# A change to a kernel

A Trainium2 kernel in raw Bass. Each change is traced through the code before it is run; then its result is given, and at the end why.

## The inputs

From the reference program:

~~~python
kernel_name = 'mk_seq_postln_d1_jaxref_r4_0c7530'
_drawn_inputs = setup_inputs
def setup_inputs(seed: int=0):
    np.random.seed(seed)
    _w = jnp.asarray
    def _L0_attn_setup():
        import jax, jax.numpy as jnp
        import numpy as np
        B, T, D = (1, 1024, 256)
        H, KD, VD = (16, 64, 64)
        MIN_THETA, MAX_THETA = (1.0, 10000.0)
        def _sin_cos(t, d, dtype):
            half = d // 2
            p = jnp.arange(half, dtype=dtype) / (half - 1)
            thetas = MIN_THETA * (MAX_THETA / MIN_THETA) ** p
            pos = jnp.arange(t, dtype=dtype)[:, None] / thetas[None, :]
            return (jnp.sin(pos), jnp.cos(pos))
        def _rope(x, sin, cos):
            d = x.shape[-1] // 2
            x_hi, x_lo = (x[..., :d], x[..., d:])
            y_lo = x_lo * cos + x_hi * sin
            y_hi = x_hi * cos - x_lo * sin
            return jnp.concatenate([y_lo, y_hi], axis=-1)
        key = jax.random.key(seed)
        k0, k1, k2 = jax.random.split(key, 3)
        x = jax.random.normal(k0, (B, T, D), dtype=jnp.float32)
        W_in = jax.random.normal(k1, ((2 * KD + VD) * H, D), dtype=jnp.float32) * 0.02
        b_in = jnp.zeros(((2 * KD + VD) * H,), dtype=jnp.float32)
        W_out = jax.random.normal(k2, (D, H * VD), dtype=jnp.float32) * 0.02
        b_out = jnp.zeros((D,), dtype=jnp.float32)
        return {'x': x, 'W_in': W_in, 'b_in': b_in, 'W_out': W_out, 'b_out': b_out}
    _L0_attn_in = _L0_attn_setup()
    def _L0_ffn_setup():
        import jax, jax.numpy as jnp
        import numpy as np
        N_EXPERTS = 16
        TOP_K = int(N_EXPERTS * 0.2)
        EPS = 1e-12
        key = jax.random.key(seed)
        ks = jax.random.split(key, 6)
        B, T, D, H, E = (4, 256, 256, 512, N_EXPERTS)
        x = jax.random.normal(ks[0], (B, T, D), dtype=jnp.float32)
        gate = jax.random.normal(ks[1], (D, E), dtype=jnp.float32)
        W1 = jax.random.normal(ks[2], (E, D, H), dtype=jnp.float32) * (1.0 / np.sqrt(D))
        b1 = jax.random.normal(ks[3], (E, H), dtype=jnp.float32) * 0.02
        W2 = jax.random.normal(ks[4], (E, H, D), dtype=jnp.float32) * (1.0 / np.sqrt(H))
        b2 = jax.random.normal(ks[5], (E, D), dtype=jnp.float32) * 0.02
        return {'x': x, 'gate': gate, 'W1': W1, 'b1': b1, 'W2': W2, 'b2': b2}
    _L0_ffn_in = _L0_ffn_setup()
    _d = {'L0_attn_x': _L0_attn_in['x'], 'L0_attn_W_in': _L0_attn_in['W_in'], 'L0_attn_b_in': _L0_attn_in['b_in'], 'L0_attn_W_out': _L0_attn_in['W_out'], 'L0_attn_b_out': _L0_attn_in['b_out'], 'L0_ffn_gate': _L0_ffn_in['gate'], 'L0_ffn_W1': _L0_ffn_in['W1'], 'L0_ffn_b1': _L0_ffn_in['b1'], 'L0_ffn_W2': _L0_ffn_in['W2'], 'L0_ffn_b2': _L0_ffn_in['b2']}
    _x0 = _d['L0_attn_x']
    _d['L0_attn_x'] = jax.random.normal(jax.random.fold_in(jax.random.key(seed), 1), (4, 1024, 256), dtype=_x0.dtype)
    del _x0
    return _d
def setup_inputs(seed=0):
    import zlib
    import numpy as np
    out = dict(_drawn_inputs(seed))
    spreads = {'L0_attn_b_in': (0.0, 0.1), 'L0_attn_b_out': (0.0, 0.1)}
    factors = {'L0_ffn_b1': 5.124, 'L0_ffn_b2': 3.541}
    for name, (base, spread) in spreads.items():
        noise = np.random.default_rng([zlib.crc32(name.encode()), seed]).standard_normal(out[name].shape)
        drawn = base * np.exp(spread * noise) if base else spread * noise
        out[name] = jnp.asarray(drawn.astype(out[name].dtype))
    for name, factor in factors.items():
        out[name] = (out[name] * factor).astype(out[name].dtype)
    return out
~~~

## The kernel

This version passes the check below. Parts that the changes do not touch are left out, as marked.

~~~python
from contextlib import ExitStack
import numpy as np
import concourse.bass as bass
from concourse import mybir
ALU = mybir.AluOpType
ACT = mybir.ActivationFunctionType
AX_X = mybir.AxisListType.X
F32 = mybir.dt.float32
F32R = mybir.dt.float32r
BF16 = mybir.dt.bfloat16
F16 = mybir.dt.float16
I32 = mybir.dt.int32
U32 = mybir.dt.uint32
P = 128
B, T, D = 4, 1024, 256
H, HD = 16, 64
HALF = HD // 2
NTOK = B * T
TILES = NTOK // P
TB = T // P
DK = D // P
PAIRS = H // 2
STEPS = B * PAIRS
MASKED = -1.0e30
EPS = 1e-5
# ... lines 26 to 34 left out
M5.0+ r2++ G1- r3++ z0 M5.1+ o1- M6.0+ R0 M6.1+ R1 M7.0+ R2 R3 G0 z1 M7.1+ o2- M8.0+ M8.1+ M9.0+ o3- M9.1+ M10.0+
# ... lines 36 to 52 left out
def root_guess(engine, link, variance, value, root, factor):
    link(engine.tensor_scalar(value, variance, EPS, None, ALU.add))
    link(engine.tensor_copy(factor, value.bitcast(I32)))
    link(engine.tensor_scalar(root.bitcast(I32), factor, -0.5, float(0x5F3759DF), ALU.mult, ALU.add))
def root_step(engine, link, value, root, factor):
    link(engine.tensor_tensor(factor, root, root, ALU.mult))
    link(engine.tensor_tensor(factor, factor, value, ALU.mult))
    link(engine.tensor_scalar(factor, factor, -0.5, 1.5, ALU.mult, ALU.add))
    link(engine.tensor_tensor(root, root, factor, ALU.mult))
def token_rows(S, t):
    return (S["x1a"] if t < 2 * TB else S["x1b"])[:, t % (2 * TB), :]
# ... lines 64 to 68 left out
def query_unit(u):
# ... lines 70 to 72 left out
    first = 384 if blk == 4 else 512
    return (blk, 0, first, False) if u % 2 == 0 else (blk, first, (blk + 1) * P - first, True)
ZEROS_FROM, ZERO_PIECES = 12, 11
ZERO_TILES = (TILES + 1) // ZERO_PIECES
# ... lines 77 to 81 left out
def misc_before(event, turn):
    i = [e for e, _ in MISC].index(event)
# ... lines 84 to 91 left out
def attention_phase(nc, A, dram, shared):
# ... lines 93 to 96 left out
    with ExitStack() as ctx:
        def sb(name, shape, dt):
            return ctx.enter_context(nc.sbuf_tensor(name, shape, dt))
        def sem(name):
            return ctx.enter_context(nc.semaphore(name))
        x1 = shared["x1b"]
# ... lines 103 to 125 left out
        bias = sb("bias", [P, 3, PAIRS], F32)
# ... lines 127 to 130 left out
        mv = sb("mv", [P, TB, 2], F32)
        ln = [sb(f"ln_{i}", [P, TB], F32) for i in range(4)]
        mrow = [sb(f"mrow{c}", [8, P], F32R) for c in range(2)]
        b_ps = ctx.enter_context(nc.psum_tensor("b_ps", [P, 2, 512], F32))
        a_ps = ctx.enter_context(nc.psum_tensor("a_ps", [P, 2, 512], F32))
        y_ps = ctx.enter_context(nc.psum_tensor("y_ps", [P, 512], F32))
        g_ps = ctx.enter_context(nc.psum_tensor("g_ps", [P, 2, 512], F32))
        t_ps = ctx.enter_context(nc.psum_tensor("t_ps", [P, 512], F32))
# ... lines 139 to 199 left out
        def turns(turn, order, last=None, end=None):
            for it in range(-2, STEPS + 1):
                turn(it, it % 4, last if last and it == STEPS else end if end and it == STEPS - 1 else order)
# ... lines 203 to 205 left out
        block = ctx.enter_context(nc.Block())
        @block.sync
        def _(sp):
# ... lines 209 to 221 left out
            for half in range(2):
                for qk in range(2):
                    for hh in range(2):
                        src = b_in[qk * 1024:(qk + 1) * 1024].rearrange("(n h f d) -> f h d n", h=2, f=2, d=HALF)[half, hh]
                        o = 32 * (2 * qk + hh)
                        sp.dma_start(bias[o:o + 32, half, :], src,
                                     allow_slow_non_contiguous=True).then_inc(m["bias_in"], 16)
            sp.dma_start(bias[:, 2, :], b_in[2048:3072].rearrange("(n r) -> r n", r=P),
                         allow_slow_non_contiguous=True).then_inc(m["bias_in"], 16)
            for c, t in enumerate((yT, inv)):
# ... lines 232 to 239 left out
            for i, (what, p) in enumerate(W_UNITS):
# ... lines 241 to 256 left out
            def part(rows, c):
                return rows[..., 512 * c:512 * c + 512]
            def put_halves(n, s, c):
# ... lines 260 to 264 left out
                for a, t in enumerate((hi, lo)):
# ... lines 266 to 289 left out
            def put_zeros(i, first, end):
                rows = dram[f"sum{i}"].rearrange("(t p) d -> p t d", p=P)[:, first:end, :]
                sp.dma_start(rows, zeros.broadcast_to([P, end - first, D])).then_inc(shared["sums_in"], 16)
            def put_tile(b, i):
                rows = x1[:, b % 2 * TB + i, :]
                sp.wait_ge(m["normed"], TB * b + i + 1)
                sp.dma_start(xn[b][:, i, :], rows).then_inc(m["x_st"], 16)
                sp.dma_start(first_sum[:, TB * b + i, :], rows).then_inc(m["x_st"], 16)
            def move_tile(b, place, i):
                rows = x1[:, b % 2 * TB + i, :]
                if place == LN_STORE and b < B - 2:
                    put_tile(b, i)
                if place == LN_STORE + 1 and b < B - 2:
                    sp.wait_ge(m["x_st"], 32 * (TB * b + i + 1))
                    sp.dma_start(rows, xv[b + 2][:, i, :]).then_inc(m["x_back"], 16)
            def turn(it, place):
                for i, (e, ahead) in enumerate(SP_ORDER):
# ... lines 307 to 314 left out
                    elif kind == "S":
# ... lines 316 to 349 left out
            put_zeros(0, TILES, TILES + 1)
# ... lines 351 to 358 left out
        def _(pool):
# ... lines 360 to 372 left out
            def link(ins):
                links[0] += 1
                ins.then_inc(m["ln_chain"], 1)
                pool.wait_ge(m["ln_chain"], links[0])
            def roots(b, j):
                value, root, factor, shift = (part[:] for part in ln)
                if j == 0:
                    pool.wait_ge(m["ln_mean"], b + 1)
                    root_guess(nc.gpsimd, link, mv[:, :, 1], value, root, factor)
                else:
                    root_step(nc.gpsimd, link, value, root, factor)
                if j == 3:
                    link(nc.gpsimd.tensor_scalar(factor, mv[:, :, 0], -1.0, None, ALU.mult))
                    nc.gpsimd.tensor_tensor(shift, factor, root, ALU.mult).then_inc(m["ln_ready"], 1)
            def turn(it, phase, order):
                for e, ahead in order:
# ... lines 389 to 392 left out
                    half, cs = q % 2, slice(512 * (q // 2), 512 * (q // 2) + 512)
                    if kind == "p":
                        rows = it % PAIRS - 2
                        if not 0 <= rows < 4:
# ... lines 397 to 400 left out
                        last = it - 1 if rows == 0 else it - 2
                        pool.wait_ge(m["o_done"], 4 * last + rows + 1)
                        two = x1[:, it // PAIRS % 2 * TB + 2 * rows:it // PAIRS % 2 * TB + 2 * rows + 2, :]
                        nc.gpsimd.tensor_tensor(two, two, bout[:].rearrange("p (a d) -> p a d", a=1).broadcast_to([P, 2, D]),
                                                ALU.add).then_inc(m["biased"], 1)
# ... lines 406 to 408 left out
                    elif kind == "a":
# ... lines 410 to 413 left out
                        nc.gpsimd.tensor_tensor(roped[:], rot[:, 0, :], rot[:, 1, :],
                                                ALU.subtract if half else ALU.add).then_inc(m["added"], 1)
# ... lines 416 to 427 left out
                    elif kind == "K":
# ... lines 429 to 435 left out
                        if q == 5:
                            wait_for(pool, m["d_fill"], 2 * n, n - 1)
                            sums, old = acc[:, 1], probs(4)
                        else:
                            pool.wait_ge(m["sum_p"], P_SUMS * n + q - 5)
                            sums = old = acc[:, 1, :, 512 - w:512]
                        nc.gpsimd.tensor_tensor(sums, old, probs(q), ALU.add).then_inc(m["sum_p"], 1)
            turns(turn, POOL_ORDER)
        @block.tensor
        def _(pe):
            pe.wait_ge(m["consts"], 5)
            def transposes(u, blocks):
# ... lines 448 to 451 left out
                for i, block_ in enumerate(blocks):
                    ins = nc.tensor.transpose(setup_bank(u)[:, i * P:(i + 1) * P], block_, ident[:])
                ins.then_inc(m["setup_tr"], 1)
            def x_transposes(first, end):
                for u in range(first, end):
# ... lines 457 to 459 left out
            def late_transposes():
                x_transposes(EARLY - NW, NX)
                pe.wait_ge(m["wo_in"], 16)
                for i, (r, c) in enumerate(WO_UNITS):
# ... lines 464 to 467 left out
            for u, (what, p) in enumerate(W_UNITS):
# ... lines 469 to 489 left out
            def query_scores(s, h, u):
                blk, k0, w, _ = query_unit(u)
# ... lines 492 to 494 left out
            def key_scores(s, h, k):
                half, j, w = key_unit(k)
                out, js, qs = b_ps[:, h, 0:w], slice(j * P, j * P + P), slice(512 * half + 512 - w, 512 * half + 512)
# ... lines 498 to 512 left out
            def turn(it, phase, order):
                for e, ahead in order:
# ... lines 515 to 538 left out
                    elif kind == "F":
                        first = isinstance(n, int) and n < 2
                        if q == 0:
                            wait_for(pe, m["v_taken"], 2 * n, n - 1)
                            if not first:
# ... lines 544 to 546 left out
                        if q < 2 and not first:
                            pe.wait_ge(x_ld[q], 16 * (n // PAIRS + 1))
                        if q == 2 and s == 0 and not first:
# ... lines 550 to 640 left out
        def _(act):
            def high_halves(first, end):
                for u in range(first, end):
# ... lines 644 to 650 left out
            def finish_high_halves():
                high_halves(EARLY, NW + NX)
                for i, (r, c) in enumerate(WO_UNITS):
# ... lines 654 to 658 left out
            def turn(it, phase, order):
                for e, ahead in order:
# ... lines 661 to 707 left out
                    elif kind == "y":
# ... lines 709 to 714 left out
                        nc.scalar.activation(row, row, ACT.Identity, bias=ln[3][:, i:i + 1], scale=ln[1][:, i:i + 1])\
# ... lines 716 to 738 left out
        def _(dve):
            def low_halves(first, end):
                for u in range(first, end):
# ... lines 742 to 748 left out
            def v_bias(p):
                if p == 0:
                    dve.wait_ge(m["wo_ev"], 4)
                    nc.vector.tensor_scalar(vo[:], woT[:, 0, :], bias[:, 2, 0:1], None, ALU.mult)\
                        .then_inc(m["vo_done"], 1)
                else:
                    dve.wait_ge(m["vo_done"], p)
                    nc.vector.scalar_tensor_tensor(out=vo[:], in0=woT[:, p, :], scalar=bias[:, 2, p:p + 1], in1=vo[:],
                                                   op0=ALU.mult, op1=ALU.add).then_inc(m["vo_done"], 1)
            def averages(b, u):
                dve.wait_ge(m["ln_stat"], 4 * b + u + 1)
                for i in (2 * u, 2 * u + 1):
                    ins = nc.vector.bn_aggr(mv[:, i, :], stats[:, i, :])
                return ins
            def moments(b, u):
                dve.wait_ge(m["o_done"], 4 * PAIRS * (b + 1))
                if u == 0:
                    wait_for(dve, m["normed"], TB * b, b - 1)
                for i in (2 * u, 2 * u + 1):
                    ins = nc.vector.bn_stats(stats[:, i, :], x1[:, b % 2 * TB + i, :])
                ins.then_inc(m["ln_stat"], 1)
                if u:
                    averages(b, u - 1)
                if u == 3:
                    averages(b, u).then_inc(m["ln_mean"], 1)
            def turn(it, phase, order):
                for e, ahead in order:
# ... lines 776 to 779 left out
                    if kind == "z":
# ... lines 781 to 783 left out
                        if LN_STATS <= place < LN_STATS + 2:
                            moments(b, 2 * (place - LN_STATS) + q)
                    elif kind == "M":
# ... lines 787 to 790 left out
                        if diagonal:
                            nc.vector.tensor_tensor_reduce(
                                masked[:, h, 0:w], a_ps[:, h, 0:w], causal[:, 512 - w:512], -1.0, -MASKED, ALU.add,
# ... lines 794 to 804 left out
                    elif kind == "r":
# ... lines 806 to 808 left out
                        cs = slice(512 * c, 512 * c + 512)
                        for k, (src, tab) in enumerate(((1, cos), (0, sin)) if half == 0 else ((0, cos), (1, sin))):
                            ins = nc.vector.scalar_tensor_tensor(out=rot[:, k, :], in0=g_ps[:, src, :],
                                                                 scalar=bias[:, src, bass.ds(n % PAIRS, 1)],
                                                                 in1=tab[:, cs], op0=ALU.add, op1=ALU.mult)
# ... lines 814 to 816 left out
                        if n == 2 and q == 0:
                            dve.wait_ge(m["bout_sum"], 1)
                            dve.wait_ge(shared["small_in"], 32)
                            nc.vector.tensor_tensor(bout[:], y_ps[:, 0:D], bout[:], ALU.add).then_inc(m["bout_all"], 1)
                    elif kind == "k":
# ... lines 822 to 825 left out
                        sums = acc[:, 0, :, 512 - w:512]
# ... lines 827 to 829 left out
                        elif q == 1:
                            ins = nc.vector.tensor_tensor(sums, probs(0)[:, :, P:512], probs(1), ALU.add)
                        else:
                            dve.wait_ge(m["sum_d"], D_SUMS * n + q)
                            ins = nc.vector.tensor_tensor(sums, sums, probs(q), ALU.add)
                        ins.then_inc(m["sum_d"], 1)
                    elif kind == "s":
# ... lines 837 to 844 left out
                        sums = acc[:, 1, :, 512 - w:512]
                        nc.vector.tensor_tensor(sums, sums, probs(q), ALU.add).then_inc(m["sum_d"], 1)
                    elif kind == "R":
                        c, i = q // 4, q % 4
                        part = inv[:, c, i * P:(i + 1) * P]
                        if n == STEPS - 1 and c == 1:
                            if i == 0:
                                dve.wait_ge(m["d_fill"], 2 * n + 2)
                            nc.vector.reciprocal(part, b_ps[:, 0, i * P:(i + 1) * P]).then_inc(inv_done[c], 1)
                        else:
                            dve.wait_ge(m["d_taken"], 2 * n + c + 1)
                            nc.vector.reciprocal(part, part).then_inc(inv_done[c], 1)
                    elif kind == "P":
                        dve.wait_ge(inv_done[1], 4 * n + 2 * q + 2)
                        dve.wait_ge(m["y_taken"], 2 * n + 2)
                        cs = slice(2 * P * q, 2 * P * q + 2 * P)
                        nc.vector.tensor_tensor(yT[:, 1, cs], yT[:, 1, cs], inv[:, 1, cs], ALU.mult)\
                            .then_inc(m["g_done"], 1)
                    elif kind == "G":
                        dve.wait_ge(inv_done[q], 4 * (n + 1))
                        dve.wait_ge(m["y_taken"], 2 * n + q + 1)
                        nc.vector.tensor_tensor(yT[:, q, :], yT[:, q, :], inv[:, q, :], ALU.mult)\
                            .then_inc(m["g_done"], 1)
                    elif kind == "o":
                        dve.wait_ge(m["o_fill"], 4 * n + q + 1)
                        wait_for(dve, m["o_done"], 4 * (n - 1) + q + 1, n - 1)
                        dve.wait_ge(m["x_back"], 16 * 2 + 16 * TB * max(n // PAIRS - 1, 0))
                        if n % PAIRS == max(2, q + 1):
                            dve.wait_ge(m["biased"], 4 * (n // PAIRS) + q + 1)
                        first = n // PAIRS % 2 * TB + 2 * q
                        rows = x1[:, first:first + 2, :].rearrange("p t d -> p (t d)")
                        rows_ps = b_ps[:, 1, :] if n == STEPS - 1 and q == 3 else t_ps[:]
                        nc.vector.tensor_tensor(rows, rows_ps, rows, ALU.add).then_inc(m["o_done"], 1)
            low_halves(0, EARLY)
            dve.wait_ge(m["tab_in"], 32)
            dve.wait_ge(m["bias_in"], 16 * 9)
            turns(turn, DVE_ORDER, DVE_LAST, DVE_END)
E_, TOPK, HID = 16, 3, 512
HK = HID // P
XIN = 8
AHEAD = 4
LOAD = 4
LOADS = 8
SUMS = 2
# ... lines 889 to 896 stand in the diff
    src_i, dst_i, etile, ident = (S[k] for k in "src_i dst_i etile ident".split())
    with ExitStack() as ctx:
        def sb(name, shape, dt):
            return ctx.enter_context(nc.sbuf_tensor(name, shape, dt))
        b1row = sb("b1row", [E_, HID], F32)
        tri = sb("tri", [P, P], BF16)
        ones = sb("ones", [P, P], BF16)
        stats = sb("r_stats", [P, TB, 6], F32)
        mv = sb("r_mv", [P, TB, 2], F32)
        r = [sb(f"r_ln_{i}", [P, TB], F32) for i in range(4)]
        HOT = 4
        BATCHES = TOPK * TILES // HOT
        PLACES_HOT = 4
        BLOCKS = TILES // HOT
        LG = 8
        GROUPS = TILES // LG
        GROUP_ORDER = (2, 0, 1, 3)
        UNITS_DONE = (TILES - LG) // 2
        FIRST = GATED // 2
        xtt = sb("xtt", [P, 2, 512], F32)
        prob = sb("gprob", [P, TILES, E_], F32)
        tmp = sb("gtmp", [P, TILES, E_], F32)
        red = sb("red", [P, 2, TILES], F32)
        top = sb("top", [P, TILES, 8], F32)
        topi = sb("topi", [P, TILES, 8], U32)
        topf = sb("topf", [P, TOPK, TILES], F32)
        io16 = sb("io16", [P, E_], F32)
        iot = sb("iot", [P, SLOT_TILES], F32)
        early = sb("early", [P, TOPK + 3, TILES * E_], F32)
        oh = early[:, 0:TOPK, :].rearrange("p k (t e) -> p k t e", e=E_)
        mask = early[:, TOPK, :].rearrange("p (t e) -> p t e", e=E_)
# ... lines 928 to 932 left out
        maskb = sb("gmaskb", [P, TILES, E_], BF16)
        pads = sb("pads", [P, E_, TILES], F32)
# ... lines 935 to 939 left out
        slotf = sb("slotf", [P, TOPK, TILES], F32)
        sloti = sb("sloti", [P, 3, TOPK, TILES], I32)
        row_of = sb("row_of", [P, TOPK * TILES], BF16)
        tile_of = sb("tile_of", [P, TOPK * TILES], BF16)
        part = sb("part", [P, BLOCKS], F32)
        quarter = sb("quarter", [P, HOT], F32)
        minus_row = sb("minus_row", [P, TOPK * TILES], F32)
# ... lines 947 to 953 left out
        tr_ps = ctx.enter_context(nc.psum_tensor("tr_ps", [P, 2, 512], F32))
        lg_ps = ctx.enter_context(nc.psum_tensor("lg_ps", [P, 512], F32))
        b1_ps = ctx.enter_context(nc.psum_tensor("b1_ps", [P, 512], F32))
        pre_ps = ctx.enter_context(nc.psum_tensor("pre_ps", [P, 512], F32))
        all_ps = ctx.enter_context(nc.psum_tensor("all_ps", [P, 512], F32))
        lt_ps = [all_ps, pre_ps]
        lt_sb = [slots, inc]
        bb_ps = ctx.enter_context(nc.psum_tensor("bb_ps", [P, 512], F32))
        x1_in = [ctx.enter_context(nc.semaphore(f"x1_in{b}")) for b in range(2)]
        early_lg = S["early_lg"]
        def logits_of(i):
            return (lg_ps, bb_ps)[i % 2][:].rearrange("p (t e) -> p t e", e=E_)[:, 0:LG, :]
        def tiles_of(i):
            return slice(GROUP_ORDER[i] * LG, GROUP_ORDER[i] * LG + LG)
# ... lines 968 to 970 left out
        m = {k: ctx.enter_context(nc.semaphore(k)) for k in names}
        block = ctx.enter_context(nc.Block())
        def columns(a):
            first = TILES * (a // BLOCKS) + a % BLOCKS
            return slice(first, first + TILES - BLOCKS + 1, BLOCKS)
        @block.sync
        def _(sp):
            xn = dram["xn"][:, E_:E_ + D].rearrange("(b t p) d -> b p t d", b=B, p=P)
            for b in range(2):
                sp.dma_start(S["x1a"][:, b * TB:(b + 1) * TB, :], xn[b]).then_inc(x1_in[b], 16)
# ... lines 981 to 987 left out
            first = dram["sum0"].rearrange("(t p) d -> p t d", p=P)
            sp.dma_start(first[:, 3 * TB:4 * TB, :], S["x1b"][:, TB:2 * TB, :]).then_inc(S["sums_in"], 16)
            sp.wait_ge(m["r_xtr"], UNITS_DONE - FIRST)
            sp.dma_start(S["x1a"][:], A["b2"].rearrange("(a e) d -> a e d", a=1).broadcast_to([P, E_, D]))\
                .then_inc(S["biases_in"], 16)
# ... lines 993 to 996 left out
        def _(pool):
# ... lines 998 to 1004 left out
            for t, pattern, base, mult in ((ioq, [[1, P]], 0, 0), (unused, [[0, SLOT_TILES]], NTOK, 1),
                                           (part, [[P, BLOCKS]], 1, 1), (quarter, [[NTOK // HOT, HOT]], 0, 0)):
                pool.iota(t[:], pattern=pattern, base=base, channel_multiplier=mult,
# ... lines 1008 to 1012 left out
        def _(pe):
# ... lines 1014 to 1037 left out
            UNITS = TILES // 2
            for u in range(FIRST, UNITS):
# ... lines 1040 to 1045 left out
                for i in range(2):
                    for k in range(DK):
                        ins = nc.tensor.transpose(tr_ps[:, u % 2, (2 * i + k) * P:(2 * i + k + 1) * P],
                                                  token_rows(S, GROUP_ORDER[u // 4] * LG + 2 * (u % 4) + i)
# ... lines 1050 to 1081 left out
        def _(act):
# ... lines 1083 to 1094 left out
            def normalize(i):
                row = token_rows(S, TILES - LG + i)
                act.wait_ge(m["r_rs"], 1)
                nc.scalar.activation(row, row, ACT.Identity, bias=r[3][:, i:i + 1], scale=r[1][:, i:i + 1])\
                    .then_inc(m["r_x1"], 1)
            def exponents(g):
                ts = tiles_of(g)
                act.wait_ge(m["r_sub"], g + 1)
                nc.scalar.activation(prob[:, ts], tmp[:, ts], ACT.Exp).then_inc(m["r_exp"], 1)
            for u in range(FIRST, TILES // 2):
                take_transposes(u)
                for i in {7: (0,), 8: (1, 2), 9: (3, 4), 10: (5, 6), 11: (7,)}.get(u, ()):
                    normalize(i)
                if u == UNITS_DONE:
                    act.wait_ge(m["r_x1"], LG)
                    act.dma_start(dram["xn"][:, E_:E_ + D].rearrange("(b t p) d -> b p t d", b=B, p=P)[B - 1], S["x1b"][:, TB:2 * TB, :])\
# ... lines 1111 to 1113 left out
            take_logits(TILES // 4 - 1)
            exponents(GROUPS - 1)
            for a in range(BATCHES):
                s = a % PLACES_HOT
                if a in SHARED:
# ... lines 1119 to 1122 left out
                    nc.scalar.activation(near[:, shared % 2, :], ioq[:], ACT.Square, bias=minus_row[:, last:last + 1])\
# ... lines 1124 to 1127 left out
                nc.scalar.activation(coded[:, s], tile_hot[:, s], ACT.Identity,
                                     scale=part[:, a % BLOCKS:a % BLOCKS + 1]).then_inc(m["r_code"], 1)
                if a in SHARED:
                    act.wait_ge(m["r_near"], shared + 1)
                    nc.scalar.activation(row_hot[:, s, HOT - 1, :], near[:, shared % 2, :], ACT.Relu, scale=-1.0, bias=1.0)\
                        .then_inc(m["r_row_a"], 1)
        @block.vector
        def _(dve):
            chain = [0]
            def link(ins):
                chain[0] += 1
                ins.then_inc(m["r_chain"], 1)
                dve.wait_ge(m["r_chain"], chain[0])
# ... lines 1141 to 1145 left out
            for i in range(LG):
                ins = V.bn_stats(stats[:, i, :], token_rows(S, TILES - LG + i))
            link(ins)
            for i in range(LG):
                ins = V.bn_aggr(mv[:, i, :], stats[:, i, :])
            link(ins)
            value, root, factor, shift = (part_[:] for part_ in r)
            root_guess(V, link, mv[:, :, 1], value, root, factor)
            for _ in range(3):
                root_step(V, link, value, root, factor)
            V.scalar_tensor_tensor(out=shift, in0=mv[:, :, 0], scalar=-1.0, in1=root, op0=ALU.mult,
                                   op1=ALU.mult).then_inc(m["r_rs"], 1)
            def choose(g):
                ts = tiles_of(g)
                kept = GATED if g == 0 else 0
                rows = [early_lg[:, i, :] for i in range(kept)] + [logits_of(g)[:, i, :] for i in range(kept, LG)]
                if kept:
                    dve.wait_ge(S["early_in"], 1)
                    first = slice(ts.start, ts.start + kept)
                    for i in range(kept):
                        ins = V.max(top[:, ts.start + i, :], rows[i])
                    link(ins)
                    V.tensor_tensor(tmp[:, first], early_lg[:], top[:, first, 0:1].broadcast_to([P, kept, E_]), ALU.subtract)
                    for i in range(kept):
                        V.max_index(topi[:, ts.start + i, :], top[:, ts.start + i, :], rows[i])
                dve.wait_ge(m["r_lgt"], 2 * (g + 1) - FIRST // 2)
                for i in range(kept, LG):
                    ins = V.max(top[:, ts.start + i, :], rows[i])
                link(ins)
                rest = slice(ts.start + kept, ts.stop)
                V.tensor_tensor(tmp[:, rest], logits_of(g)[:, kept:LG, :],
                                top[:, rest, 0:1].broadcast_to([P, LG - kept, E_]), ALU.subtract)
                for i in range(kept, LG):
                    ins = V.max_index(topi[:, ts.start + i, :], top[:, ts.start + i, :], rows[i])
                ins.then_inc(m["r_sub"], 1)
                dve.wait_ge(m["r_sub"], g + 1)
                link(V.tensor_copy(topf[:, :, ts], topi[:, ts, 0:TOPK].rearrange("p t k -> p k t")))
                for k in range(TOPK):
                    ins = V.tensor_tensor(oh[:, k, ts], bt(io16[:], LG), bc(topf[:, k, ts], E_), ALU.is_equal)
                link(ins)
                link(V.tensor_tensor(mask[:, ts], oh[:, 0, ts], oh[:, 1, ts], ALU.add))
                V.tensor_tensor(maskb[:, ts], mask[:, ts], oh[:, 2, ts], ALU.add).then_inc(m["r_mask"], 1)
            def weigh(g):
                ts = tiles_of(g)
                some, sums = red[:, 0, ts], red[:, 1, ts]
                dve.wait_ge(m["r_mask"], g + 1)
                dve.wait_ge(m["r_exp"], g + 1)
                link(V.tensor_tensor(tmp[:, ts], prob[:, ts], maskb[:, ts], ALU.mult))
                link(V.tensor_reduce(some, tmp[:, ts], AX_X, ALU.add))
                link(V.reciprocal(sums, some))
                V.tensor_tensor(tmp[:, ts], tmp[:, ts], bc(sums, E_), ALU.mult).then_inc(m["r_gates"], 1)
# ... lines 1197 to 1206 left out
            def begun_experts():
                link(V.tensor_tensor_scan(cnt[:, 3, :], cnt[:, 2, :], pads[:, 0, 0:E_], 0.0, ALU.add, ALU.add))
                link(V.tensor_tensor(cnt[0:E_, 4, :], cnt[0:E_, 3, :], ident[0:E_, 0:E_], ALU.mult))
                link(V.tensor_reduce(cnt[0:E_, 5, 0:1], cnt[0:E_, 4, :], AX_X, ALU.add))
# ... lines 1211 to 1213 left out
            link(V.tensor_reduce(cnt[:, 0, :], all_ps[:].rearrange("p (e t) -> p e t", e=E_), AX_X, ALU.add))
            link(V.tensor_scalar(cnti[:, 0, :], cnt[:, 0, :], float(P - 1), None, ALU.add))
            link(V.tensor_scalar(cnti[:, 1, :], cnti[:, 0, :], 7, None, ALU.logical_shift_right))
            link(V.tensor_copy(cnt[:, 2, :], cnti[:, 1, :]))
            link(V.scalar_tensor_tensor(out=pads[:, 1:E_, 0], in0=cnt[:, 2, 0:E_ - 1], scalar=float(P),
                                        in1=cnt[:, 0, 0:E_ - 1], op0=ALU.mult, op1=ALU.subtract))
            link(V.tensor_tensor_scan(inc, all_ps[:], pads[:].rearrange("p e t -> p (e t)"), 0.0, ALU.add, ALU.add))
            link(V.tensor_tensor(slots, pre_ps[:], inc, ALU.add))
            per_choice = slots.rearrange("p (k e t) -> p k t e", k=1, e=E_).broadcast_to([P, TOPK, TILES, E_])
            link(V.tensor_tensor(oh, oh, per_choice, ALU.mult))
            link(V.tensor_reduce(slotf[:], oh, AX_X, ALU.add))
# ... lines 1225 to 1228 left out
            V.tensor_scalar(minus_row[:], sloti[:, 1].rearrange("p k t -> p (k t)"), -1.0, None, ALU.mult)
            V.tensor_copy(tile_of[:], sloti[:, 2].rearrange("p k t -> p (k t)")).then_inc(m["r_slots"], 1)
            dve.wait_ge(m["r_slots"], 1)
            for a in range(BATCHES):
# ... lines 1233 to 1238 left out
                rows = dve_rows(a)
                by_dve = slice(some.start, some.start + (rows - 1) * BLOCKS + 1, BLOCKS)
                V.tensor_tensor(row_hot[:, s, 0:rows], bt(ioq[:], rows), bc(row_of[:, by_dve], P), ALU.is_equal)\
# ... lines 1242 to 1250 left out
            V.tensor_reduce(value, found.rearrange("p i c -> p c i"), AX_X, ALU.add)
            link(V.scalar_tensor_tensor(out=back, in0=found, scalar=0.5, in1=bc(quarter[:], SLOT_TILES), op0=ALU.is_gt,
                                        op1=ALU.mult))
            V.scalar_tensor_tensor(out=more, in0=value, scalar=0.5, in1=unused[:], op0=ALU.is_lt, op1=ALU.mult)
            link(V.tensor_reduce(which, back.rearrange("p i c -> p c i"), AX_X, ALU.add))
            link(V.scalar_tensor_tensor(out=place, in0=value, scalar=-1.0, in1=which, op0=ALU.add, op1=ALU.add))
            V.tensor_scalar(src_i[:], place, 0.0, None, ALU.max)
            V.scalar_tensor_tensor(out=dst_i[:], in0=place, scalar=0.0, in1=more, op0=ALU.max, op1=ALU.add)
def expert_phase(nc, A, dram, S):
    src_i, dst_i = S["src_i"], S["dst_i"]
    w1, w2, b1T, etile, ident = S["w1"], S["w2"], S["b1T"], S["etile"], S["ident"]
    with ExitStack() as ctx:
        def sb(name, shape, dt):
            return ctx.enter_context(nc.sbuf_tensor(name, shape, dt))
        def psum(name):
            return ctx.enter_context(nc.psum_tensor(name, [P, 2, 512], F32))
        xin = sb("xin", [P, XIN, E_ + D], F32)
        xT = sb("mxT", [P, 2, D], F32)
        w1_now = sb("w1_now", [P, 2, DK, HID], F32)
        hT = sb("hT", [P, 2, HID], F32)
        y = sb("y", [P, 2, D], F32)
        x_ps, h_ps, yo_ps = psum("x_ps"), psum("h_ps"), psum("yo_ps")
        names = "m_xtr m_xT m_w1 m_h m_hT m_y m_biased m_ytaken".split()
        biases = S["x1a"]
        m = {k: ctx.enter_context(nc.semaphore(k)) for k in names}
        xs_ld = [ctx.enter_context(nc.semaphore(f"xs_ld{s}")) for s in range(XIN)]
        ys_st = [ctx.enter_context(nc.semaphore(f"ys_st{s}")) for s in range(2)]
        block = ctx.enter_context(nc.Block())
        LOOPS = SLOT_TILES // XIN - 1
        LAST = XIN * LOOPS
        LEFT = USED_TILES - LAST
        def scattered(s):
            return 16 * ((USED_TILES + 1 - s) // SUMS)
        def done(t):
            return t + 3
        @block.sync
# ... lines 1287 to 1293 stand in the diff
        def _(pool):
            def gather(t):
                pool.indirect_dma_start(
                    out=xin[:, t % XIN, :], out_offset=None, in_=dram["xn"],
                    in_offset=bass.IndirectOffsetOnAxis(ap=src_i[:, t:t + 1], axis=0)).then_inc(xs_ld[t % XIN], 16)
            for t in range(AHEAD):
                gather(t)
            pool.wait_ge(S["sums_in"], 16 * (ZERO_PIECES + 2))
            for t in range(USED_TILES):
                if t + AHEAD < USED_TILES:
                    pool.wait_ge(m["m_xtr"], done(t))
                    gather(t + AHEAD)
                pool.wait_ge(m["m_ytaken"], done(t))
                if t >= SUMS:
                    pool.wait_ge(ys_st[(t - SUMS) % 2], 16 * ((t - SUMS) // 2 + 1))
                pool.indirect_dma_start(
                    out=dram[f"sum{t % SUMS}"], out_offset=bass.IndirectOffsetOnAxis(ap=dst_i[:, t:t + 1], axis=0),
                    in_=y[:, t % 2, :], in_offset=None, compute_op=ALU.add).then_inc(ys_st[t % 2], 16)
            for s in range(2):
                pool.wait_ge(ys_st[s], scattered(s))
        @block.tensor
        def _(pe):
            def expert(t):
                return pe.value_load(etile[0:1, bass.ds(t, 1)], min_val=0, max_val=E_ - 1)
            def turn_x(t, s):
                pe.wait_ge(xs_ld[s], 16 * (t // XIN + 1))
                pe.wait_ge(m["m_xT"], done(t - 2))
                for k in range(DK):
                    ins = nc.tensor.transpose(x_ps[:, s % 2, k * P:(k + 1) * P], xin[:, s, E_ + k * P:E_ + (k + 1) * P],
                                              ident[:])
                ins.then_inc(m["m_xtr"], 1)
# ... lines 1325 to 1360 left out
        def _(act):
# ... lines 1362 to 1365 left out
            def take_y(t, place):
# ... lines 1367 to 1369 left out
                nc.scalar.activation(y[:, s, :], y[:, s, :], ACT.Copy, scale=xin[:, place, bass.ds(e, 1)])\
# ... lines 1371 to 1387 left out
        def _(dve):
# ... lines 1389 to 1393 left out
            def take_hT(t, s):
# ... lines 1395 to 1397 left out
                for c in range(HK):
                    ins = nc.vector.tensor_scalar(hT[:, s, c * P:(c + 1) * P], h_ps[:, s, c * P:(c + 1) * P],
                                                  b1T[:, c, bass.ds(e, 1)], 0.0, ALU.add, ALU.max)
                ins.then_inc(m["m_hT"], 1)
            def add_bias(t, s):
                e = dve.value_load(etile[0:1, bass.ds(t, 1)], min_val=0, max_val=E_ - 1)
                dve.wait_ge(m["m_y"], done(t))
                if not (isinstance(t, int) and t < 2):
                    dve.wait_ge(ys_st[s], 16 * pairs(t))
                nc.vector.tensor_tensor(y[:, s, :], yo_ps[:, s, 0:D],
                                        biases[:, bass.ds(e, 1), :].rearrange("p a d -> p (a d)"), ALU.add)\
                    .then_inc(m["m_biased"], 1)
            def step(t, s, left=XIN):
                if left > 2:
                    fetch_w1(t + 2, s % 2)
                if left > 1:
                    take_hT(t + 1, (s + 1) % 2)
                add_bias(t, s % 2)
            dve.wait_ge(S["biases_in"], 16)
            dve.sem_inc(m["m_hT"], 2)
            dve.sem_inc(m["m_biased"], 2)
            dve.sem_inc(m["m_w1"], 2)
            fetch_w1(0, 0)
            fetch_w1(1, 1)
            take_hT(0, 0)
            for t in range(XIN):
                step(t, t)
            with nc.vector.Fori(1, LOOPS) as it:
                for s in range(XIN):
                    step(it * XIN + s, s)
            for s in range(LEFT):
                step(LAST + s, s, LEFT - s)
def combine_phase(nc, A, dram, S, out):
    HALF_TILES = 2 * TB
    with ExitStack() as ctx:
        def sb(name, shape, dt):
            return ctx.enter_context(nc.sbuf_tensor(name, shape, dt))
# ... lines 1435 to 1443 stand in the diff
        out_v = out.rearrange("b (t p) d -> p (b t) d", p=P)
        def rows(g):
            return slice(LOAD * g, LOAD * (g + 1))
        def sums_of(g):
            return S["x1b"][:, rows(g), :] if g < LOADS // 2 else got0[:, rows(g - LOADS // 2), :]
# ... lines 1449 to 1469 stand in the diff
        @block.gpsimd
        def _(pool):
            for g in range(LOADS):
                pool.wait_ge(S["both_in"][g], 32)
                nc.gpsimd.tensor_tensor(sums_of(g), sums_of(g), got1[:, rows(g), :], ALU.add)\
                    .then_inc(m["c_added"], 1)
        @block.scalar
# ... lines 1477 to 1491 stand in the diff
            V = nc.vector
            def link(ins):
                chain[0] += 1
# ... lines 1495 to 1526 stand in the diff
            return ctx.enter_context(nc.sbuf_tensor(name, shape, dt))
        S = {"vo": sb("vo", [P, D], F32),
             "bout": sb("bout", [P, D], F32), "gate": sb("gate_sb", [P, DK, E_], F32),
             "x1b": sb("x1b", [P, 2 * TB, D], F32), "ident": sb("ident", [P, P], F32),
             "small_in": ctx.enter_context(nc.semaphore("small_in")),
             "sums_in": ctx.enter_context(nc.semaphore("sums_in")),
             "early_lg": sb("early_lg", [P, GATED, E_], F32), "early_in": ctx.enter_context(nc.semaphore("early_in"))}
        attention_phase(nc, A, dram, S)
        S.update(x1a=sb("x1a", [P, 2 * TB, D], F32), src_i=sb("src_i", [P, SLOT_TILES], I32), dst_i=sb("dst_i", [P, SLOT_TILES], I32),
                 etile=sb("etile", [1, SLOT_TILES], I32), biases_in=ctx.enter_context(nc.semaphore("biases_in")))
        S["both_in"] = [ctx.enter_context(nc.semaphore(f"both_in{g}")) for g in range(LOADS)]
        with ExitStack() as inner:
            S["w1"] = inner.enter_context(nc.sbuf_tensor("w1", [P, E_, DK, HID], F32))
            S["w2"] = inner.enter_context(nc.sbuf_tensor("w2", [P, E_, HK, D], F32))
            S["b1T"] = inner.enter_context(nc.sbuf_tensor("b1T", [P, HK, E_], F32))
            routing_phase(nc, A, dram, S)
            expert_phase(nc, A, dram, S)
        combine_phase(nc, A, dram, S, out)
def scratch(nc):
    shapes = {"xsplit": [B, P, 2 * DK * T], "wsplit": [PAIRS + PAIRS // 2, P, 2 * DK * 256], "hilo": [2, 2, P, 2, T], "xn": [NTOK, E_ + D]}
    shapes.update({f"sum{i}": [NTOK + P, D] for i in range(SUMS)})
    return {k: nc.dram_tensor(f"scratch_{k}", v, F32, kind="Internal").ap() for k, v in shapes.items()}
_INS = {'L0_attn_x': 'x', 'L0_attn_W_in': 'W_in', 'L0_attn_b_in': 'b_in', 'L0_attn_W_out': 'W_out',
        'L0_attn_b_out': 'b_out', 'L0_ffn_gate': 'gate', 'L0_ffn_W1': 'W1', 'L0_ffn_b1': 'b1', 'L0_ffn_W2': 'W2',
        'L0_ffn_b2': 'b2'}
def rotary_tables():
    p = np.arange(HALF, dtype=np.float32) / np.float32(HALF - 1)
    thetas = np.float32(10000.0) ** p
    pos = np.arange(T, dtype=np.float32)[:, None] / thetas[None, :]
    scale = np.float32(1.0 / np.sqrt(HD))
    def rows(table):
        return np.ascontiguousarray(np.concatenate([table.T * scale] * 2 + [table.T] * 2, axis=0))
    return rows(np.cos(pos)), rows(np.sin(pos))
# ... lines 1560 to 1575 left out
~~~

## The check

Each version is built for the chip and then run in the instruction-level simulator with its race detector on. The run must end, and the outputs must be finite and agree with the reference within bounds. A version can fail by a data race, a semaphore race, a deadlock, NaN or inf, wrong values, a read of memory that it has not written, or a refusal by the build. The simulator fills memory that was never written with NaN and refuses most reads of bytes that still belong to an earlier tile.

## Change 1, to the kernel above

~~~diff
--- before.py
+++ after.py
@@ -889,8 +889,8 @@
 SLOT_TILES = (NTOK * TOPK + E_ * (P - 1)) // P
 USED_TILES = SLOT_TILES
 SLOT_TILES += -SLOT_TILES % XIN
-PART = 2
-LAST_PART = TILES - LOAD * PART
+PARTS = ((0, 2), (2, 4), (4, 6), (6, 7), (7, 8))
+AHEAD_LOADS = 3
 def routing_phase(nc, A, dram, S):
     bout, gate = S["bout"], S["gate"]
     w1, w2, b1T = S["w1"], S["w2"], S["b1T"]
@@ -1287,7 +1287,9 @@
         def _(sp):
             sums = dram["sum1"].rearrange("(t p) d -> p t d", p=P)
             sp.wait_ge(ys_st[1], scattered(1))
-            sp.dma_start(S["x1b"][:, 0:LOAD, :], sums[:, 0:LOAD, :]).then_inc(S["both_in"][0], 16)
+            for g in range(AHEAD_LOADS):
+                rows = slice(LOAD * g, LOAD * (g + 1))
+                sp.dma_start(S["x1b"][:, rows, :], sums[:, rows, :]).then_inc(S["both_in"][g], 16)
         def pairs(t):
             return t // 2
         @block.gpsimd
@@ -1435,9 +1437,13 @@
         got0 = sb("got0", [P, HALF_TILES, D], F32)
         got1 = sb("got1", [P, TILES, D], F32)
         stats = sb("stats2", [P, TILES, 6], F32)
-        mv = sb("mv2", [P, TILES, 2], F32)
-        r = sb("r2", [P, 5, TILES], F32)
+        small = ctx.enter_context(nc.psum_tensor("small2", [P, 512], F32))
+        mv = small[:, 0:2 * TILES].rearrange("p (t a) -> p t a", a=2)
+        root_ps, near_ps = (small[:, TILES * i:TILES * (i + 1)] for i in (2, 3))
+        r = sb("r2", [P, 4, TILES], F32)
+        inverse, scales, shifts = (r[:, i, :] for i in range(3))
         eps = sb("eps2", [P, 1], F32)
+        ACT_TILES = TILES - 5
         names = "c_added c_chain c_eps c_var c_std c_rs c_act c_dve c_stored".split()
         m = {k: ctx.enter_context(nc.semaphore(k)) for k in names}
         block = ctx.enter_context(nc.Block())
@@ -1449,21 +1455,21 @@
         def sum_of(t):
             return S["x1b"][:, t, :] if t < HALF_TILES else got0[:, t - HALF_TILES, :]
         def by_act(t):
-            return t < LAST_PART or t % 4 == 3
+            return t < ACT_TILES
         def normalized(t, act):
             return sum(by_act(i) == act for i in range(t))
         def tiles_of(h):
-            return slice(LOAD * PART * h, LOAD * PART * (h + 1))
+            return slice(LOAD * PARTS[h][0], LOAD * PARTS[h][1])
         @block.sync
         def _(sp):
             sums = [dram[f"sum{i}"].rearrange("(t p) d -> p t d", p=P) for i in range(SUMS)]
             for g in range(LOADS):
-                if g:
+                if g >= AHEAD_LOADS:
                     sp.dma_start(sums_of(g), sums[1][:, rows(g), :]).then_inc(S["both_in"][g], 16)
                 sp.dma_start(got1[:, rows(g), :], sums[0][:, rows(g), :]).then_inc(S["both_in"][g], 16)
             for g in range(LOADS):
                 sp.wait_ge(m["c_act"], normalized(LOAD * (g + 1), True))
-                if g >= LOADS - PART:
+                if LOAD * (g + 1) > ACT_TILES:
                     sp.wait_ge(m["c_dve"], normalized(LOAD * (g + 1), False))
                 sp.dma_start(out_v[:, rows(g), :], got1[:, rows(g), :]).then_inc(m["c_stored"], 16)
             sp.wait_ge(m["c_stored"], 16 * LOADS)
@@ -1477,15 +1483,25 @@
         def _(act):
             act.wait_ge(m["c_eps"], 1)
             nc.scalar.activation(r[:, 3, 0:1], eps[:, 0:1], ACT.Sqrt)
-            for h in range(LOADS // PART):
+            def root(h):
                 act.wait_ge(m["c_var"], h + 1)
-                nc.scalar.activation(r[:, 0, tiles_of(h)], mv[:, tiles_of(h), 1], ACT.Sqrt, bias=eps[:, 0:1])\
+                nc.scalar.activation(root_ps[:, tiles_of(h)], mv[:, tiles_of(h), 1], ACT.Sqrt, bias=eps[:, 0:1])\
                     .then_inc(m["c_std"], 1)
+            def normalize(h, first, end):
                 act.wait_ge(m["c_rs"], h + 1)
-                for t in range(LOAD * PART * h, LOAD * PART * (h + 1)):
-                    if by_act(t):
-                        nc.scalar.activation(got1[:, t, :], sum_of(t), ACT.Identity, bias=r[:, 4, t:t + 1],
-                                             scale=r[:, 3, t:t + 1]).then_inc(m["c_act"], 1)
+                for t in range(first, end):
+                    nc.scalar.activation(got1[:, t, :], sum_of(t), ACT.Identity, bias=shifts[:, t:t + 1],
+                                         scale=scales[:, t:t + 1]).then_inc(m["c_act"], 1)
+            root(0)
+            normalize(0, 0, 8)
+            root(1)
+            normalize(1, 8, 16)
+            root(2)
+            root(3)
+            normalize(2, 16, 20)
+            root(4)
+            normalize(2, 20, 24)
+            normalize(3, 24, ACT_TILES)
         @block.vector
         def _(dve):
             chain = [0]
@@ -1495,32 +1511,43 @@
                 ins.then_inc(m["c_chain"], 1)
                 dve.wait_ge(m["c_chain"], chain[0])
             def finish(h):
-                root, first, a, rs, shift = (r[:, i, tiles_of(h)] for i in range(5))
+                ts = tiles_of(h)
                 dve.wait_ge(m["c_std"], h + 1)
-                link(V.reciprocal(first, root))
-                link(V.tensor_tensor(a, first, first, ALU.mult))
-                link(V.scalar_tensor_tensor(out=root, in0=mv[:, tiles_of(h), 1], scalar=EPS, in1=a, op0=ALU.add,
+                link(V.reciprocal(inverse[:, ts], root_ps[:, ts]))
+                link(V.scalar_tensor_tensor(out=near_ps[:, ts], in0=mv[:, ts, 1], scalar=EPS, in1=inverse[:, ts], op0=ALU.add,
                                             op1=ALU.mult))
-                link(V.tensor_scalar(a, root, -0.5, 1.5, ALU.mult, ALU.add))
-                link(V.tensor_tensor(rs, first, a, ALU.mult))
-                V.scalar_tensor_tensor(out=shift, in0=mv[:, tiles_of(h), 0], scalar=-1.0, in1=rs, op0=ALU.mult,
+                link(V.tensor_tensor(near_ps[:, ts], near_ps[:, ts], inverse[:, ts], ALU.mult))
+                link(V.tensor_scalar(near_ps[:, ts], near_ps[:, ts], -0.5, 1.5, ALU.mult, ALU.add))
+                link(V.tensor_tensor(scales[:, ts], near_ps[:, ts], inverse[:, ts], ALU.mult))
+                V.scalar_tensor_tensor(out=shifts[:, ts], in0=mv[:, ts, 0], scalar=-1.0, in1=scales[:, ts], op0=ALU.mult,
                                        op1=ALU.mult).then_inc(m["c_rs"], 1)
-            V.memset(eps[:], EPS).then_inc(m["c_eps"], 1)
-            for g in range(LOADS):
+            def moments(g):
                 dve.wait_ge(m["c_added"], g + 1)
                 for t in range(LOAD * g, LOAD * (g + 1)):
                     ins = V.bn_stats(stats[:, t, :], sum_of(t))
                 link(ins)
                 for t in range(LOAD * g, LOAD * (g + 1)):
                     ins = V.bn_aggr(mv[:, t, :], stats[:, t, :])
-                if g % PART == PART - 1:
+                if g in [end - 1 for _, end in PARTS]:
                     ins.then_inc(m["c_var"], 1)
-                    finish(g // PART)
-            dve.wait_ge(m["c_rs"], LOADS // PART)
-            for t in range(LAST_PART, TILES):
-                if not by_act(t):
-                    V.tensor_scalar(got1[:, t, :], sum_of(t), r[:, 3, t:t + 1], r[:, 4, t:t + 1], ALU.mult, ALU.add)\
-                        .then_inc(m["c_dve"], 1)
+            V.memset(eps[:], EPS).then_inc(m["c_eps"], 1)
+            moments(0)
+            moments(1)
+            moments(2)
+            finish(0)
+            moments(3)
+            moments(4)
+            finish(1)
+            moments(5)
+            moments(6)
+            finish(2)
+            moments(7)
+            finish(3)
+            finish(4)
+            dve.wait_ge(m["c_rs"], len(PARTS))
+            for t in range(ACT_TILES, TILES):
+                V.tensor_scalar(got1[:, t, :], sum_of(t), scales[:, t:t + 1], shifts[:, t:t + 1], ALU.mult, ALU.add)\
+                    .then_inc(m["c_dve"], 1)
 def post_ln_block(nc, A, dram, out):
     with ExitStack() as ctx:
         def sb(name, shape, dt):
~~~

### Trace

1. The hunks in order.
   - Constants: `PARTS` (group ranges ending at 2, 4, 6, 7, 8) and `AHEAD_LOADS = 3` replace `PART` and `LAST_PART`.
   - Expert sync queue: three loads of `sum1` into `x1b` tiles 0-11, on `both_in[0..2]`; before, only tiles 0-3.
   - Combine storage: `mv`, `root_ps` and `near_ps` become slices of one PSUM tensor `small2`; `r` shrinks from 5 rows to 4; `ACT_TILES = 27`.
   - Combine sync: loads of `sum1` are skipped for g < 3; the `c_dve` wait condition changes.
   - ACT: `root` and `normalize` are split and interleaved.
   - DVE: `moments` and `finish` are interleaved, the Newton step is reordered, and the tail covers tiles 27-31.

2. Are the early loads safe? `USED_TILES` = 14320 // 128 = 111. `scattered(1)` = 16 * (111 // 2) = 16 * 55, and odd t from 1 to 109 gives 55 scatters, so every write of `sum1` has landed. Tiles 8-11 of `x1b` were the source of two routing stores, to `sum0` and to `xn`. The pool queue waits `sums_in` for 16 * (`ZERO_PIECES` + 2) before its first scatter, which by the printed increments covers the `sum0` store. The semaphore of the `xn` store is on a left-out line; the gathers of those rows depend on that store. In the expert code shown, biases come from `x1a` and nothing reads `x1b`. No fault shows here.

3. Do the `both_in` counts agree? For g = 0, 1, 2 the expert block adds 16 and the `got1` load adds 16, total 32. For g = 3 to 7 both adds come in combine, total 32. The pool waits for 32, which is the full sum in each case. `sums_of(g)` is `x1b` for g < 4, so the three early destinations are the ones that the pool adds.

4. Shapes and space: with `TILES` = 32, `mv` is columns 0-63 as [P, 32, 2], `root_ps` is 64-95 and `near_ps` is 96-127. All lie in the first 512 bytes of one 2 KiB bank. Combine has no other PSUM tensor in the diff, and SBUF use falls by one row of `r`. The dummy Sqrt writes `r[:, 3, 0:1]`, the fourth row, which exists and is apart from `inverse`, `scales`, `shifts`.

5. Operand legality: a VectorE instruction may take one PSUM tensor input. `near_ps = (mv + EPS) * inverse` has one PSUM input; the next multiply has `near_ps` and SBUF `inverse`; shifts takes `mv` and SBUF `scales`. ACT reads `mv` and writes fp32 `root_ps`. All writes are 4-byte. The algebra is inv * (1.5 - 0.5 * (var + eps) * inv * inv), the same Newton step as before. Dependent DVE steps are linked.

6. Can the queues deadlock? DVE order: moments 0, 1 (`c_var` 1), 2, finish 0, moments 3 (`c_var` 2), 4, finish 1, moments 5 (3), 6 (4), finish 2, moments 7 (5), finish 3, finish 4. ACT: root 0, normalize 0, root 1, normalize 1, root 2, root 3, normalize part 2, root 4, the rest. finish 2 needs `c_std` 3, given by root 2 on `c_var` 3. root 4 needs `c_var` 5, which follows finish 2 and moments 7, neither waiting on it. No cycle.

7. Do the output stores wait enough? For g = 0 the wait is `c_act` 4. For g = 5, 24 is not above 27, so `c_act` 24 alone. For g = 6, `c_act` 27 and `c_dve` 1; for g = 7, `c_act` 27 and `c_dve` 5. ACT produces 8 + 8 + 4 + 4 + 3 = 27 and DVE 5. `normalize(3, 24, 27)` waits `c_rs` 4, and part 3 is tiles 24-27. These counts close.

8. What does the shared bank mean? The Trainium skill's page on PSUM states that ScalarE and VectorE on the same bank and quadrant at once is a collision, even for disjoint columns and even for two reads, and that ordering must be by bank. Before the change `mv` and the roots were in SBUF, where disjoint columns were harmless. Now every pair of ACT root and DVE `bn_aggr` or `finish` instruction needs an order.

9. First pair. moments(1) raises `c_var` to 1, and ACT's `root(0)` reads `mv` and writes `root_ps`. DVE goes on into `moments(2)`, whose only waits are `c_added` 3 and its own chain; then `V.bn_aggr(mv[:, t, :], stats[:, t, :])` writes the same bank. The wait for `c_std` 1 comes only in `finish(0)`, after these writes. Does another semaphore order them? `c_added` comes from the pool, which does not wait for ACT; `c_chain` is DVE's own. Nothing orders them, although four `bn_stats` may separate them in time.

10. Middle pair. `root(2)` raises `c_std` to 3, then ACT runs `root(3)` once `c_var` is 4. DVE raises `c_var` to 4 at the end of `moments(6)` and enters `finish(2)`, which needs only `c_std` 3. If ACT is behind, `root(2)` finishing releases DVE's `reciprocal(inverse, root_ps)` just as `root(3)` is next on ACT. If DVE is behind, the `c_var` increment releases `root(3)` just as DVE starts `finish(2)`. In both cases the instructions use the one bank with no wait between them, and their starts nearly coincide. Here timing does not rescue the code.

11. Last pair. `root(4)` starts on `c_var` 5, raised by the end of `moments(7)`, while `finish(3)` needs only `c_std` 4, already given by `root(3)`. The same overlap is possible again. Byte ranges are disjoint throughout, so values would agree if banks did not matter; the collision is the fault.

12. Weighing: the loads, counts, operands and arithmetic close. The unclosed point is the bank shared by ACT and DVE, unordered from `root(0)` against `moments(2)` on, and close to simultaneous at `root(3)` against `finish(2)`. The forecast is a race report for a PSUM bank conflict in the combine phase.

Verdict before the run: it fails with a data race (chance of passing: 17 in 100).

### Result

The version failed with a data race.

~~~text
PsumBankConflict: PSUM bank conflict (core 0): DVE WRITE(small2) and the earlier Activation WRITE(small2) both use PSUM bank 0, partitions 0-31, and nothing orders them: the earlier instruction is Activation instruction #1589 and engine DVE is only synchronized with Activation instructions through #1587.
Prior Instruction I-26853 : ACT Activation wait:S[c_var]>=1 out=[dt.float32@small2_set+64:[[512, 128], [1, 8]]] in=[dt.float32@small2_set+1:[[512, 128], [2, 8]], dt.float32@eps2_set:[[1, 128], [1, 1]], 1, 0] func=ActivationFunctionType.Sqrt  update:S[c_std]++1
Current Instruction I-26923 : DVE BNStatsAggregate wait:S[c_chain]>=3 out=[dt.float32@small2_set+16:[[512, 128], [1, 2]]] in=[dt.float32@stats2_set+48:[[192, 128], [1, 6]]] 
~~~

## Trying a fix

Step 9 found this: the message's Activation write at `small2_set+64` is `root(0)`, after `c_var` 1; the DVE write at `+16` is `moments(2)`'s first `bn_aggr`, waiting only on `c_chain` 3. Steps 10 and 11 name further pairs. Separate banks per part cure all.

~~~diff
--- before.py
+++ after.py
@@ -1438,7 +1438,8 @@
         got1 = sb("got1", [P, TILES, D], F32)
         stats = sb("stats2", [P, TILES, 6], F32)
-        small = ctx.enter_context(nc.psum_tensor("small2", [P, 512], F32))
-        mv = small[:, 0:2 * TILES].rearrange("p (t a) -> p t a", a=2)
-        root_ps, near_ps = (small[:, TILES * i:TILES * (i + 1)] for i in (2, 3))
+        small = [ctx.enter_context(nc.psum_tensor(f"small2_{h}", [P, 512], F32)) for h in range(len(PARTS))]
+        def small_of(h):
+            mv = small[h][:, 0:2 * TILES].rearrange("p (t a) -> p t a", a=2)
+            return mv, small[h][:, 2 * TILES:3 * TILES], small[h][:, 3 * TILES:4 * TILES]
         r = sb("r2", [P, 4, TILES], F32)
         inverse, scales, shifts = (r[:, i, :] for i in range(3))
@@ -1485,4 +1486,5 @@
             nc.scalar.activation(r[:, 3, 0:1], eps[:, 0:1], ACT.Sqrt)
             def root(h):
+                mv, root_ps, _ = small_of(h)
                 act.wait_ge(m["c_var"], h + 1)
                 nc.scalar.activation(root_ps[:, tiles_of(h)], mv[:, tiles_of(h), 1], ACT.Sqrt, bias=eps[:, 0:1])\
@@ -1513,4 +1515,5 @@
             def finish(h):
                 ts = tiles_of(h)
+                mv, root_ps, near_ps = small_of(h)
                 dve.wait_ge(m["c_std"], h + 1)
                 link(V.reciprocal(inverse[:, ts], root_ps[:, ts]))
@@ -1523,4 +1526,5 @@
                                        op1=ALU.mult).then_inc(m["c_rs"], 1)
             def moments(g):
+                mv = small_of([g < end for _, end in PARTS].index(True))[0]
                 dve.wait_ge(m["c_added"], g + 1)
                 for t in range(LOAD * g, LOAD * (g + 1)):
~~~

Within part h's bank, DVE fills `mv`, `c_var` releases the root on ACT, and `c_std` releases `finish(h)`; ACT never returns to that bank. Other parts use other banks. Combine now takes five of the eight banks, and the earlier phases' PSUM tensors in the printed code close with their contexts. SBUF use and every semaphore count stay. A fault hidden behind the first, perhaps on a left-out line, is the remaining risk. Chance of passing: 90 in 100.

The patched version passed the check.

The pass confirms that one bank per part closes the reported fault and the pairs of steps 10 and 11; no run tested those alone, and the patched version was not run on a chip. It is a cure: existing waits order each bank, and no overlap is given up, only four more PSUM banks.

## Why change 1 failed

The rule comes from the Trainium skill's page on PSUM: accesses of two engines must be ordered by bank and quadrant, disjoint columns and paired reads included.

In the passing kernel `mv` and `r` lay in SBUF, and `finish` with its `c_std` wait directly followed the `c_var` increment.

On a chip. By that page a chip would be harmed when accesses overlap: `PSUM_COLLISION`, wrong reads, dropped writes. For the named pair four `bn_stats` and a chain wait come between, so an overlap there depends on timing; `root(3)` beside `finish(2)` is likelier. Not run on a chip.

The trace in hindsight. The forecast was right. Step 9 decided it and names the very pair in the message; step 8 supplied the rule. Step 4 is false in "SBUF use falls by one row of `r`": `mv2` also left SBUF, so the fall is 64 + 32 fp32 values, 384 bytes per partition. Step 2 rested on left-out lines for the gathers' dependence on the `xn` store; the patched version keeps those early loads and passes, which settles that doubt for the simulator. The further pairs in steps 10 and 11 are not named by the message; in the patched version the two sides of each lie in different banks.

To carry over. When small per-tile statistics move from SBUF into one PSUM tensor while work is interleaved across ScalarE and VectorE, check every pair of accesses from the two engines by bank and quadrant rather than by columns. Look first at what the producer does between its increment and its next wait on the consumer.
